# A change to a kernel

A Trainium2 kernel in raw Bass. Each change is traced through the code before it is run; then its result is given, and at the end why.

## The inputs

From the reference program:

~~~python
kernel_name = 'mk_adj_preln_d4_adj_r2_0abb9e'
~~~

The reference program's inputs, by name, type and shape:

~~~text
x: float32 [2048, 128]
adj: float32 [2048, 2048]
L0_gnn_W: float32 [128, 128]
L0_gnn_b: float32 [128]
L1_gnn_W1: float32 [64, 128]
L1_gnn_W2: float32 [64, 64]
L1_gnn_W3: float32 [64, 128]
L1_gnn_U1: float32 [2, 128, 128]
L1_gnn_U2: float32 [2, 128, 128]
L1_gnn_ln_g: float32 [128]
L1_gnn_ln_b: float32 [128]
L2_gnn_W: float32 [128, 128]
L3_gnn_weight: float32 [128, 128]
L3_gnn_bias: float32 [128]
~~~

## The kernel

This version passes the check below. Parts that the changes do not touch are left out, as marked.

~~~python
from contextlib import ExitStack, contextmanager
import numpy as np
import concourse.bass as bass
from concourse import mybir
ALU = mybir.AluOpType
ACT = mybir.ActivationFunctionType
AX = mybir.AxisListType
F32 = mybir.dt.float32
I32 = mybir.dt.int32
U8 = mybir.dt.uint8
P = 128
N = 2048
NT = N // P
DA = 64
BK = 512
G = BK // P
NB = NT // G
# ... lines 18 to 30 left out
UNIT = 2 * P
UNITS = N // UNIT
# ... lines 33 to 40 left out
MAXNORM = float(np.float32(1.0 - 1e-5))
CLIP = float(np.float32(1.0 - 1e-7))
ATANH_MAXNORM = 0.5 * float(np.log((1.0 + MAXNORM) / (1.0 - MAXNORM)))
TINY = 1e-15
W1T, W3T, W2T, U1T, U2T, L2WT, L3WT = 0, 1, 2, 3, 5, 7, 8
B0, LNG, LNB, B3 = 0, 1, 2, 3
class Steps:
    def __init__(self, eng, sem):
        self.eng, self.sem, self.base, self.n = eng, sem, 0, 0
    def put(self, ins):
        ins.then_inc(self.sem, 1)
        self.n += 1
    def wait(self, back=0):
        self.eng.wait_ge(self.sem, self.base + self.n - back)
# ... lines 55 to 61 left out
    def loop(self, i, trips, each):
        at = self.base + self.n
# ... lines 64 to 67 left out
def over(ap, shape):
    return ap.unsqueeze(2).to_broadcast(shape)
def gnn_kernel(nc, x, adj, W0, b0, W1, W2, W3, U1, U2, ln_g, ln_b, L2W, L3W, b3, out):
# ... lines 71 to 77 left out
    with ExitStack() as ctx:
# ... lines 79 to 82 left out
        AT = sb("AT", [P, UNITS, NT, UNIT])
        row = AT[:, :, :, :].rearrange("p u j c -> p (u j c)").rearrange("p (r n) -> p r n", n=N)
        EA = sb("EA", [P, G, N])
# ... lines 86 to 88 left out
        R = sb("R", [P, NT, P])
        XT = sb("XT", [P, N])
        XR = XT[:, :].rearrange("p (t c) -> p t c", c=P)
        keys = K[0:DA, :, :].rearrange("p t c -> p (t c)")
        wide_keys = K[:, :, :].rearrange("p t c -> p (t c)")
        ST = [sb(f"ST{i}", [P, BK]) for i in range(2)]
        T = sb("T", [P, G, P])
        WT = sb("WT", [P, 9, P])
        BC = sb("BC", [P, 4, P])
# ... lines 98 to 118 left out
        M = EA[:, 2, :].rearrange("p (t c) -> p t c", c=P)
        xs = EA[:, 1, 0:BK]
        hs = EA[:, 1, BK:2 * BK]
        U = EA[:, 0, :].rearrange("p (t c) -> p t c", c=P)
# ... lines 123 to 130 left out
        ex = sb("ex", [P, 2, 3 * NT])
        sm = sb("sm", [P, 6, G])
# ... lines 133 to 140 left out
        soft, num, den, pa, pb, ahead, seen8, after, f_old = [se[:, m, :] for m in range(9)]
# ... lines 142 to 165 left out
        hy = EA[:, 1, 2 * BK:2 * BK + 12 * NT].rearrange("p (m t) -> p m t", t=NT)
        sqj = EA[:, 3, 0:BK].rearrange("p (k c) -> p k c", c=P)
        hm = EA[:, 1, 2 * BK + 12 * NT:2 * BK + 13 * NT].bitcast(I32)
        PS = ctx.enter_context(nc.psum_tensor("PS", [P, 8, BK], F32))
        def bank(b):
            return PS[:, b, :]
        def halves(b):
            return PS[:, b, :].rearrange("p (a c) -> p a c", c=UNIT)
        def rows(b):
            return PS[:, b, :].rearrange("p (k c) -> p k c", c=P)
        names = """in_x in_small ident_ok expo_ok wt_t wt_ok nat_sum nat_act at_t at_out pw_in pw_out h_ready h_t h_st
            s_mm s_out nd_ok deg_t deg_s deg_d1 deg_d2 y_ok ps_mm ps_st ps_t ps_u ps_row ps_z z_dma
# ... lines 178 to 180 left out
            mx_mm mx_sb af_in af_out out_ok bc_dma root_ok z_summed h3_sq mx_sq
            sure_steps ksum_ok mean_mm mean_ok lnz_ok gap_ok guess_steps guess_ok
            cs_ok at_saved un_half un_st un_t un_row un_pr un_z th_ok sum_ok roots_ok fin_sq bias_ok h2_t h2_st hw_mm x2_ok zero_ok
            ln_steps ln_sq ln_var ln_pow ln_root ln_y ln_t ln_ts ln_x ln_x2 h2_act diag_ok"""
        (in_x, in_small, ident_ok, expo_ok, wt_t, wt_ok, nat_sum, nat_act, at_t, at_out, pw_in, pw_out,
         h_ready, h_t, h_st, s_mm, s_out, nd_ok, deg_t, deg_s, deg_d1, deg_d2, y_ok, ps_mm, ps_st,
# ... lines 187 to 189 left out
         m_mm, h2_ok, m_st, m_t, xc_ok, xc_t, xc_st, xc_mm, h3_ok, h3_t, h3_st, mx_mm, mx_sb, af_in,
         af_out, out_ok, bc_dma, root_ok, z_summed, h3_sq, mx_sq, sure_steps,
         ksum_ok, mean_mm, mean_ok, lnz_ok, gap_ok, guess_steps, guess_ok,
         cs_ok, at_saved, un_half, un_st, un_t, un_row, un_pr, un_z, th_ok, sum_ok, roots_ok, fin_sq, bias_ok, h2_t, h2_st, hw_mm, x2_ok, zero_ok,
# ... lines 194 to 199 left out
        out_done = [sem(f"out_done{i}") for i in range(2)]
        one_from = {"pe": (s_mm, h_t, ps_t, xc_mm, mx_mm, h3_t),
                    "act": (h_st, s_out, ps_st, mx_sb), "dve": (ps_row,)}
        def start_at_one(eng, name):
            for s in one_from[name]:
# ... lines 205 to 215 stand in the diff
            return (nat_in[t % G], 16 * (NB + 1 + t // G)) if t < RING else (nat_eb[t % G], 16)
        def turned_at(b, h):
            return bank(h if b == 0 else 4 + h)
        def summed_at(b, h):
            return bank(2 + h if b == 0 else 6 + h)
# ... lines 221 to 233 left out
        small = [(W0s, W0), (BC[:, B0, :], b0.unsqueeze(0).to_broadcast([P, P])), (raw[0:DA, 0, :], W1),
# ... lines 235 to 239 left out
        def _(sp):
# ... lines 241 to 244 left out
            for t in range(G, NT):
                done, count = row_sum_done(t - G)
                sp.wait_ge(at_t, 4 * (t - G + 1))
                sp.wait_ge(done, count)
                sp.dma_start(EA[:, t % G, :], adj_tiles[:, t, :]).then_inc(nat_in[t % G], 16)
            sp.wait_ge(deg_s, 1)
            sp.dma_start(deg_dram, ST[1][0:NT, 0:P]).then_inc(deg_d1, 16)
# ... lines 252 to 256 left out
            with sp.Fori(0, UNITS) as u:
                sp.dma_start(keep_at[:, bass.ds(u, 1), :, :], AT[:, bass.ds(u, 1), :, :]).then_inc(at_saved, 16)
# ... lines 259 to 270 left out
            def back(u):
                sp.dma_start(AT[:, u, :, :], keep_at[:, u, :, :]).then_inc(at_back[u // 2], 16)
# ... lines 273 to 279 left out
            for n, src in ((1, ln_g), (2, ln_b), (3, b3)):
                sp.dma_start(BC[:, n, :], src.unsqueeze(0).to_broadcast([P, P])).then_inc(bc_dma, 16)
            sp.wait_ge(kept_ok, 2 * NB - 1)
            for t in range(RING):
                if t >= G:
                    sp.wait_ge(m_mm, t - G + 1)
                natural_load(t)
            sp.wait_ge(kept_ok, 2 * NB)
            for t in range(RING, NT):
# ... lines 289 to 295 stand in the diff
            back(1)
            for b in range(NB):
                sp.wait_ge(out_ok, b + 1)
                sp.dma_start(out_rows[:, b * G:(b + 1) * G, :], kept_pos[b % 2]).then_inc(out_done[b % 2], 16)
            for q in range(2):
                sp.wait_ge(out_done[q], 16 * NB // 2)
        @block.gpsimd
        def _(pool):
# ... lines 304 to 307 left out
            pool.memset(ex[:, 0, :], -0.5).then_inc(expo_ok, 1)
            pool.memset(ex[:, 1, :], 0.5).then_inc(expo_ok, 1)
            pool.wait_ge(ident_ok, 1)
            pool.wait_ge(expo_ok, 2)
            def power(dst, src, e, n, count):
                pool.wait_ge(pw_in, count)
                pool.tensor_tensor(dst, src, ex[:, e, 0:n], ALU.pow).then_inc(pw_out, 1)
            with pool.Fori(0, NB) as i:
                power(sm[:, 3, :], sm[:, 2, :], 0, G, i + 1)
            n = NB
            power(Dn[:, :], rs[:, :], 0, NT, n + 1)
            power(ndr[:, :], nd[:, :], 0, NT, n + 2)
            n += 2
            def keys_zeroed(b, count):
                pool.wait_ge(x1_dma[b], 16)
                if count > 0:
                    pool.wait_ge(zero_ok, count)
# ... lines 325 to 327 left out
            pool.wait_ge(pw_out, n + NB - 1)
# ... lines 329 to 332 left out
            pool.memset(ST[1][DA:P, :], 0.0).then_inc(zero_ok, 1)
            pool.wait_ge(zero_ok, NB)
            power(sm[:, 3, :], sm[:, 2, :], 0, G, n + NB)
            n += NB
            pool.wait_ge(pw_out, n)
            keys_zeroed(NB - 1, NB)
            pool.wait_ge(zero_ok, NB + 1)
            power(esc[:, :], cs[:, :], 1, NT, n + 1)
            n += 1
            for gi in range(STEPS * NB):
# ... lines 343 to 345 left out
                pool.tensor_tensor(sZ[:, gi % 2, :], Z[:, gi % 2, :], ex[:, 1, 0:G], ALU.pow).then_inc(root_ok, 1)
# ... lines 347 to 349 left out
            pool.tensor_tensor(WT[:, U1T, :], ident[:, :], BC[:, LNG, :], ALU.mult).then_inc(diag_ok, 1)
            pool.wait_ge(diag_ok, 1)
            for i, (b, second) in enumerate(LN_ORDER):
                bt = slice(b * G, (b + 1) * G)
                pool.wait_ge(ln_sq, G * (i + 1))
                pool.tensor_scalar(nd[:, bt], nd[:, bt], 1.0 / P, LN_EPS, ALU.mult, ALU.add).then_inc(ln_var, 1)
                pool.wait_ge(ln_var, i + 1)
                pool.tensor_tensor(es[:, bt], nd[:, bt], ex[:, 0, 0:G], ALU.pow).then_inc(ln_pow, 1)
                pool.wait_ge(ln_pow, i + 1)
                pool.tensor_tensor(ri[:, bt], Dn[:, bt], es[:, bt], ALU.mult).then_inc(ln_root, 1)
                pool.wait_ge(ln_root, i + 1)
# ... lines 361 to 379 stand in the diff
                      1, 2 * G, n + 1 + b)
        @block.tensor
        def _(pe):
            def turn(dst, src):
                p = src.shape[0]
                return pe.transpose(dst, src, ident[0:p, 0:p])
            start_at_one(pe, "pe")
            pe.wait_ge(ident_ok, 1)
            with pe.Fori(0, NB) as i:
                for s in range(G):
# ... lines 390 to 403 left out
                    if s == 3:
# ... lines 405 to 407 left out
                        for k in range(4):
                            mm = pe.matmul(bank(1)[:, k * P:(k + 1) * P], ST[0][:, k * P:(k + 1) * P], W0s,
                                           start=True, stop=True)
                        mm.then_inc(s_mm, 1)
# ... lines 412 to 421 left out
            def first_rows(b):
                q = b % 2
                pe.wait_ge(ps_st, 1 + b + 1)
# ... lines 425 to 429 left out
            def unit_sums(u):
# ... lines 431 to 437 left out
                for j in range(NT):
                    if j % HALF == 0:
                        pe.wait_ge(slab_in[j // HALF], 16 * (u + 1))
                    mm = pe.matmul(bank(6)[:, 2 * P:4 * P], left[:, j, :], slab[:, j, :],
                                   start=(j == 0), stop=(j == NT - 1))
                    if j == HALF - 1:
                        mm.then_inc(un_half, 1)
# ... lines 445 to 448 left out
                mm.then_inc(un_half, 1)
            def unit_rows(u):
# ... lines 451 to 459 left out
                for k in range(2):
                    mm = pe.matmul(bank(7)[:, (2 + k) * P:(3 + k) * P], st[:, k * P:(k + 1) * P], WT[:, U1T + p, :],
                                   start=True, stop=True)
                mm.then_inc(un_pr, 1)
# ... lines 464 to 485 left out
            for b in range(NB):
                if b > 1:
                    pe.wait_ge(ps_st, 1 + b - 1)
                for j in range(NT):
                    if b == 0 and j % G == 0:
                        pe.wait_ge(y_ok, j // G + 1)
                    mm = pe.matmul(halves(4 + b % 2), R[:, j, :], AT[:, 2 * b:2 * b + 2, j, :],
# ... lines 493 to 497 left out
                mm.then_inc(ps_mm, 1)
# ... lines 499 to 504 left out
            def queries(step, g):
                src = XT if step == 0 else xaT
# ... lines 507 to 523 left out
            def means(step, g):
# ... lines 525 to 529 left out
                for k in range(G):
                    mm = pe.matmul(bank(6)[:, MEANS + G * (gi % 2) + k:MEANS + G * (gi % 2) + k + 1],
# ... lines 532 to 536 left out
            def logits(step, g, k):
# ... lines 538 to 547 left out
                for n in range(4):
                    mm = pe.matmul(bank(half(gi, k) + n), ST[1][:, k * P:(k + 1) * P],
# ... lines 550 to 558 left out
            def result_turned(step, g, k):
# ... lines 560 to 565 left out
                src = xa_rows[:, G * g + k, :] if step == 0 else T[:, k, :]
                turn(bank(7)[:, 0:P], src).then_inc(ex_turned, 1)
            def projected(step, g, k):
# ... lines 569 to 572 left out
                mm = pe.matmul(bank(7)[:, P:2 * P], ident[:, :], (hr if step == 0 else XR)[:, G * g + k, :],
                               start=False, stop=True)
                mm.then_inc(z_mm, 1)
            def attend(step, g, k, between=None):
# ... lines 577 to 594 left out
                def mults(b):
# ... lines 596 to 599 left out
                    for n in range(4):
                        j = 4 * b + n
                        mm = pe.matmul(bank(6)[:, 0:P], stg[b % 2][:, n * P:(n + 1) * P], left[:, j, :],
# ... lines 603 to 628 left out
            def rows_summed(b, h):
# ... lines 630 to 638 left out
                for k in range(2):
# ... lines 640 to 642 left out
                    mm = pe.matmul(to, ident[:, :], BC[:, LNB, :], start=False, stop=True)
                mm.then_inc(ln_x, 1)
            def multiplied(t):
                here, count = natural_in(t)
# ... lines 647 to 651 left out
                for n in range(4):
                    mm = pe.matmul(bank(n), hr[:, t, :], natural(t)[:, n * BK:(n + 1) * BK],
# ... lines 654 to 765 left out
            for n in range(NB):
                pe.wait_ge(m_st, n + 1)
                pe.wait_ge(h2_st, n + 1)
                for k in range(4):
                    mm = pe.matmul(bank(4 + n)[:, k * P:(k + 1) * P], ST[n % 2][:, k * P:(k + 1) * P],
                                   WT[:, L2WT, :], start=True, stop=True)
                mm.then_inc(m_t, 1)
            def own_part(b):
                for k in range(4):
                    mm = pe.matmul(bank(b)[:, k * P:(k + 1) * P], XT[:, (b * G + k) * P:(b * G + k + 1) * P],
                                   WT[:, L2WT, :], start=True, stop=True)
                mm.then_inc(hw_mm, 1)
            def combined(i, part):
                q = i % 2
                if part == 0:
                    pe.wait_ge(ps_st, 1 + NB + i + 1)
# ... lines 782 to 791 left out
                else:
                    pe.wait_ge(h3_st, 1 + i)
                    pe.wait_ge(mx_sb, 1 + i)
                    for k in range(4):
                        mm = pe.matmul(bank(2)[:, k * P:(k + 1) * P], hs[:, k * P:(k + 1) * P], WT[:, L3WT, :],
                                       start=True, stop=True)
                    mm.then_inc(mx_mm, 1)
            PARTS = {1: 0, 11: 1, 14: 2}
            for i in range(NB):
                b = ORDER[i]
                pe.wait_ge(ps_st, 1 + NB + i - 1)
                pe.wait_ge(at_back[b], 16 if b == NB - 1 else 32)
                for j in range(NT):
                    if i == 0 and j % G == 0:
                        pe.wait_ge(y_ok, NB + 1 + j // G)
                    mm = pe.matmul(halves(4 + i % 2), R[:, j, :], AT[:, 2 * b:2 * b + 2, j, :],
                                   start=(j == 0), stop=(j == NT - 1))
                    if i == 0 and j % G == G - 1:
                        own_part(ORDER[j // G])
                    if i > 0 and j in PARTS:
                        combined(i - 1, PARTS[j])
                mm.then_inc(ps_mm, 1)
            for part in range(3):
                combined(NB - 1, part)
            def last_rows(b):
                q = b % 2
                pe.wait_ge(ps_st, 1 + 2 * NB + b + 1)
                if b > 1:
                    pe.wait_ge(ps_row, 1 + 2 * NB + b - 1)
                    pe.wait_ge(fin_sq, G * (b - 1))
# ... lines 822 to 834 stand in the diff
            last_rows(NB - 1)
        @block.scalar
        def _(act):
            def settle():
                act.sem_inc(act_steps, 1)
            def copy(dst, src):
                return act.activation(dst, src, ACT.Copy)
            start_at_one(act, "act")
            act.preload_act_table_set("natural_log_exp_and_others")
            for dst, src in small:
                act.dma_start(dst, src).then_inc(in_small, 16)
            act.sem_inc(at_out, 4)
            row_junk = ST[1][:, :].bitcast(U8)
            for i in range(NB):
                for s in range(G):
                    t = i * G + s
                    if summed_by_act(t):
                        done, count = row_sum_done(t)
                        act.wait_ge(nat_in[s], 16 * (i + 1))
                        if count > 1:
                            act.wait_ge(done, count - 1)
                        act.activation(row_junk, EA[:, s, :], ACT.Copy, accum_out=nd[:, t:t + 1]).then_inc(done, 1)
                    for b in range(4):
                        act.wait_ge(at_t, 4 * t + b + 1)
                        settle()
                        copy(AT[:, bass.ds(2 * i + s // 2, 1), 4 * b:4 * b + 4, s % 2 * P:s % 2 * P + P]
                             .rearrange("p u j c -> p (u j) c"), rows(4 + b)).then_inc(at_out, 1)
                    if s == 2:
                        act.wait_ge(h_t, 1 + i + 1)
                        act.wait_ge(s_mm, 1 + i)
                        copy(ST[0][:, :], bank(0)).then_inc(h_st, 1)
                    if s == 3:
                        act.wait_ge(s_mm, 1 + i + 1)
                        settle()
                        copy(R[:, blk_tiles(i), :], rows(1)).then_inc(s_out, 1)
            act.wait_ge(wt_t, 1)
            copy(WT[:, 0, 0:DA], bank(4)[:, 0:DA]).then_inc(wt_ok, 1)
            copy(WT[:, 1, 0:DA], bank(4)[:, P:P + DA]).then_inc(wt_ok, 1)
            copy(WT[0:DA, 2, 0:DA], bank(4)[0:DA, 2 * P:2 * P + DA]).then_inc(wt_ok, 1)
            copy(WT[:, 3, :], bank(4)[:, 3 * P:4 * P]).then_inc(wt_ok, 1)
            copy(WT[:, 4:8, :], rows(5)).then_inc(wt_ok, 1)
            copy(WT[:, 8, :], bank(6)[:, 0:P]).then_inc(wt_ok, 1)
            act.wait_ge(deg_t, 1)
            copy(ST[1][0:NT, 0:P], bank(2)[0:NT, 0:P]).then_inc(deg_s, 1)
# ... lines 879 to 884 left out
            def first_out(b):
                act.wait_ge(ps_mm, b + 1)
                act.wait_ge(ps_t, 1 + b - 1)
                copy(ST[b % 2][:, :], bank(4 + b % 2)).then_inc(ps_st, 1)
            def hr_turned(b):
                act.wait_ge(h_t, 1 + NB + b + 1)
                copy(XT[:, b * BK:(b + 1) * BK], bank(b)).then_inc(h_st, 1)
# ... lines 892 to 906 left out
            copy(ST[0][0:DA, :], bank(7)[0:DA, :]).then_inc(t1_out, 1)
# ... lines 908 to 910 left out
            copy(ST[1][0:DA, :], bank(7)[0:DA, :]).then_inc(q_out, 1)
# ... lines 912 to 917 left out
            def queries(step, g):
                gi = NB * step + g
                act.wait_ge(t1_mm, gi + 1)
                copy(ST[0][0:DA, :], bank(7)[0:DA, :]).then_inc(t1_out, 1)
                act.wait_ge(q_mm, gi + 1)
                copy(ST[1][0:DA, :], bank(7)[0:DA, :]).then_inc(q_out, 1)
            def unit_sums(u):
# ... lines 925 to 927 left out
                copy(unit_st[u % 2], bank(6)[:, 2 * P:4 * P]).then_inc(un_st, 1)
            def unit_rows(u):
                p, c = u // UNITS, u % UNITS
                if p == 0:
                    act.wait_ge(un_t, u + 1)
                    for k in range(2):
                        j = 2 * c + k
                        o = act.activation(Xf[:, j, :], bank(6)[:, (2 + k) * P:(3 + k) * P], ACT.Copy,
                                           scale=ri[:, j:j + 1])
                    o.then_inc(un_row, 1)
                act.wait_ge(un_pr, u + 1)
                for k in range(2):
                    j = 2 * c + k
                    o = act.activation((R if p == 0 else XR)[:, j, :], bank(7)[:, (2 + k) * P:(3 + k) * P], ACT.Copy,
                                       scale=ri[:, j:j + 1])
# ... lines 943 to 946 left out
            def exponential(step, g, k):
# ... lines 948 to 956 left out
                act.activation(E[:, k, :], PS[:, b:b + 4, :].rearrange("p a b -> p (a b)"), ACT.Exp,
                               bias=negmax[:, g % 2, k:k + 1],
                               accum_out=Z[:, g % 2, k:k + 1]).then_inc(exp_ok, 1)
                if k == G - 1:
                    act.wait_ge(exp_ok, G * gi + G)
                    act.activation(lnz, Z[:, g % 2, :], ACT.Ln, scale=1.0 / N).then_inc(lnz_ok, 1)
            def guess(step, g):
                gi = NB * step + g
                act.wait_ge(gap_ok, gi + 1)
                act.activation(width, gap, ACT.Ln, scale=2.0).then_inc(guess_steps, 1)
                act.wait_ge(guess_steps, 2 * gi + 1)
                act.activation(width, width, ACT.Exp, scale=0.5).then_inc(guess_steps, 1)
# ... lines 969 to 985 left out
            def attend(step, g, k, between=None):
                gi = NB * step + g
                def result_out(k):
                    c = G * gi + k
                    act.wait_ge(ex_turned, c + 1)
                    dst = xaT[:, (G * g + k) * P:(G * g + k + 1) * P] if step == 0 else xa2T[:, k * P:(k + 1) * P]
# ... lines 992 to 1000 left out
                for b in range(4):
# ... lines 1002 to 1005 left out
                    copy(stg[b % 2], bank(4 + b % 2)).then_inc(e_copied, 1)
# ... lines 1007 to 1011 left out
                dst = xa_rows[:, G * g + k, :] if step == 0 else T[:, k, :]
                act.activation(dst, bank(6)[:, 0:P], ACT.Copy, scale=rS[:, g % 2, k:k + 1]).then_inc(ex_ok, 1)
# ... lines 1014 to 1016 left out
            def squared_rows(b, src):
                bt = slice(b * G, (b + 1) * G)
# ... lines 1019 to 1034 left out
            def turned_out(b, h):
# ... lines 1036 to 1038 left out
                copy(ST[0][:, 2 * h * P:2 * (h + 1) * P], turned_at(b, h)[:, 0:2 * P]).then_inc(ln_ts, 1)
# ... lines 1040 to 1136 left out
            for b in range(NB):
                act.wait_ge(h2_t, b + 1)
                copy(XT[:, b * BK:(b + 1) * BK], bank(4 + b)).then_inc(h2_st, 1)
            for n in range(NB):
                act.wait_ge(m_mm, NT)
# ... lines 1142 to 1149 stand in the diff
                    act.wait_ge(h3_t, 1 + c + 1)
                    act.wait_ge(mx_mm, 1 + c)
                    copy(hs, bank(1)).then_inc(h3_st, 1)
                    for k in range(G):
# ... lines 1154 to 1159 stand in the diff
                    copy(ST[i % 2][:, :], bank(4 + i % 2)).then_inc(ps_st, 1)
                if i > 0:
                    act.wait_ge(mx_mm, 1 + c + 1)
                    act.wait_ge(h3_sq, (c + 1) * G)
                    for k in range(G):
                        act.activation(sqj[:, k, :], rows(2)[:, k, :], ACT.Square,
# ... lines 1166 to 1192 stand in the diff
            v = Steps(dve, dve_steps)
            GP = [P, G, P]
            def tt(o, x0, x1, op):
                return dve.tensor_tensor(o, x0, x1, op)
            def ts(o, x0, s1, op1, s2=None, op2=None):
                return dve.tensor_scalar(o, x0, s1, s2, op1, op2) if op2 is not None else \
                    dve.tensor_scalar(o, x0, s1, None, op1)
            def stt(o, x0, s, op0, x1, op1, **k):
                return dve.scalar_tensor_tensor(out=o, in0=x0, scalar=s, in1=x1, op0=op0, op1=op1, **k)
            def total(o, x0, op=ALU.add):
                return dve.tensor_reduce(o, x0, AX.X, op)
            def squares(c, sq):
                for k in range(G):
                    v.put(stt(sq[:, k, :], c[:, k, :], 1.0, ALU.mult, c[:, k, :], ALU.mult,
                              accum_out=sm[:, 0, k:k + 1]))
                v.wait()
                ts(sm[:, 2, :], sm[:, 0, :], 1.0 / P, ALU.mult, LN_EPS, ALU.add).then_inc(pw_in, 1)
            def scaled(dst, c, count):
                dve.wait_ge(pw_out, count)
                for k in range(G):
                    v.put(ts(dst[:, k, :], c[:, k, :], sm[:, 3, k:k + 1], ALU.mult, 0.0, ALU.max))
                v.wait()
                dve.sem_inc(h_ready, 1)
# ... lines 1216 to 1237 left out
            for done, count in (row_sum_done(NT - 2), row_sum_done(NT - 1)):
                dve.wait_ge(done, count)
            dve.sem_inc(nd_ok, 1)
            v(ts(rs[:, :], nd[:, :], 1.0, ALU.add))
            dve.sem_inc(pw_in, 2)
            v(dve.reciprocal(ri[:, :], rs[:, :]))
            n = NB + 2
            dve.wait_ge(pw_out, n - 1)
            dve.wait_ge(s_out, 1 + NB)
            for b in range(NB):
                Rb = R[:, b * G:(b + 1) * G, :]
                tt(Rb, Rb, over(Dn[:, b * G:(b + 1) * G], GP), ALU.mult).then_inc(y_ok, 1)
            dve.wait_ge(s_mm, 1 + NB)
            dve.wait_ge(y_ok, NB)
# ... lines 1252 to 1268 left out
            for b in range(NB):
# ... lines 1270 to 1274 left out
                v.wait()
                dve.sem_inc(ps_row, 1)
# ... lines 1277 to 1279 left out
                v.wait()
                dve.sem_inc(x1_ok, 1)
# ... lines 1282 to 1287 left out
            def edge_degrees():
# ... lines 1289 to 1291 left out
                dve.sem_inc(cs_ok, 1)
                tt(cs[:, :], cs[:, :], es[:, :], ALU.mult).then_inc(pw_in, 1)
# ... lines 1294 to 1372 left out
            class Dyn:
# ... lines 1374 to 1376 left out
                def put(self, ins):
                    ins.then_inc(self.sem, 1)
                    self.n += 1
                def wait(self, back=0):
                    dve.wait_ge(self.sem, self.at + (self.n - back))
# ... lines 1382 to 1613 left out
            def group(E, gi, left):
# ... lines 1615 to 1627 left out
                for k in range(G):
# ... lines 1629 to 1631 left out
                    v.wait()
# ... lines 1633 to 1640 left out
                    if k == 2 and left > 0:
                        guess_first(gi + 1)
                        dve.sem_inc(th_ok, 1)
                if left > 1:
                    logit_mean(gi + 2)
                v.wait()
                v.put(total(seen8, tops[0][:, :, TOP - 1:SETS * TOP:TOP], ALU.max))
                for m in range(WINDOW // TOP):
                    if m > 0:
# ... lines 1650 to 1652 left out
                        v.wait()
                    for k in range(G):
                        v.put(dve.max(L[:, k, m * TOP:(m + 1) * TOP], tops[m % 2][:, k, :]))
                    v.wait()
                crossing_checked(q)
                doubtful()
                if left > 0:
                    surplus_below(nq, gi + 1, 0)
                    first_step(nq)
                    dve.sem_inc(th_ok, 1)
# ... lines 1663 to 1667 left out
                with dve.If(dve.snap(more[0])):
                    v.wait()
# ... lines 1670 to 1676 left out
                v.wait()
                v(ts(Sk[:, :], Sk[:, :], 1e-12, ALU.max))
                dve.reciprocal(rS[:, gi % 2, :], Sk[:, :]).then_inc(kept_ok, 1)
                if left > 0:
# ... lines 1681 to 1683 left out
                    v.wait()
# ... lines 1685 to 1704 left out
            def mean_of():
                v.wait()
                v(ts(sm[:, 1, :], sm[:, 0, :], 1.0 / P, ALU.mult))
            def squared(x0, scratch, q):
# ... lines 1709 to 1711 left out
                v.wait()
                v(ts(sm[:, 2 + 2 * q, :], sm[:, 0, :], 1.0 / P, ALU.mult, LN_EPS, ALU.add))
                dve.sem_inc(pw_in, 1)
# ... lines 1715 to 1721 left out
            def norm_c(b):
                dve.wait_ge(pw_out, n + 1)
                for t in range(b * G, (b + 1) * G):
                    v.put(stt(R[:, t, :], R[:, t, :], sm[:, 3, t % G:t % G + 1], ALU.mult, BC[:, LNG, :], ALU.mult))
                v.wait()
# ... lines 1727 to 1730 left out
                v(tt(hr[:, tiles(b), :], K[:, tiles(b), :], over(sm[:, 1, :], GP), ALU.subtract))
                squared(hr[:, tiles(b), :], sq[1], 1)
            def norm_d(b):
                dve.wait_ge(pw_out, n + 2)
                for t in range(b * G, (b + 1) * G):
                    v.put(ts(hr[:, t, :], hr[:, t, :], sm[:, 5, t % G:t % G + 1], ALU.mult, 0.0, ALU.max))
                v.wait()
                dve.sem_inc(h2_ok, 1)
# ... lines 1739 to 1742 left out
            for b in range(NB):
                dve.wait_ge(m_t, b + 1)
                v(tt(R[:, tiles(b), :], rows(4 + b), over(esc[:, tiles(b)], GP), ALU.mult))
                dve.sem_inc(y_ok, 1)
            for i in range(NB):
                b = ORDER[i]
                dve.wait_ge(hw_mm, i + 1)
                v(stt(K[:, tiles(b), :], rows(b), 1.0 / 9.0, ALU.mult, K[:, tiles(b), :], ALU.add))
                dve.sem_inc(x2_ok, 1)
            Ub = U[:, 0:G, :]
            v(tt(Ub[:, 0, :], BC[:, B3, :], BC[:, B3, :], ALU.mult))
            v(total(mxv[:, 0:1], Ub[:, 0, :]))
            v(dve.tensor_copy(hy[:, 2, :], mxv[:, 0:1].to_broadcast([P, NT])))
            dve.sem_inc(bias_ok, 1)
            mb = es
# ... lines 1758 to 1764 stand in the diff
                for k in range(G):
                    t = b * G + k
                    v.put(stt(K[:, t, :], rows(6)[:, k, :], ndr[:, t:t + 1], ALU.mult, K[:, t, :], ALU.add,
                              accum_out=sm[:, 0, k:k + 1]))
                mean_of()
                dve.sem_inc(ps_row, 1)
# ... lines 1771 to 1773 left out
                v(tt(h3[:, :, :], K[:, tiles(b), :], over(sm[:, 1, :], GP), ALU.subtract))
                squared(h3, Ub, 0)
                dve.wait_ge(pw_out, n + 1 + i)
                for k in range(G):
                    v.put(ts(h3[:, k, :], h3[:, k, :], sm[:, 3, k:k + 1], ALU.mult, 0.0, ALU.max))
                v.wait()
                dve.sem_inc(h3_ok, 1)
                if i > 0:
# ... lines 1782 to 1861 stand in the diff
                r = kept_pos[q]
                dve.wait_ge(ps_t, 1 + 2 * NB + b + 1)
                if b > 1:
                    dve.wait_ge(out_done[q], 16 * (b // 2))
                v(ts(r, rows(6 + q), 0.0, ALU.max))
                dve.sem_inc(ps_row, 1)
                for k in range(G):
                    v.put(stt(Ub[:, k, :], r[:, k, :], 1.0, ALU.mult, r[:, k, :], ALU.mult,
                              accum_out=sm[:, 1, k:k + 1]))
                v.wait()
                dve.sem_inc(pw_in, 1)
                dve.wait_ge(pw_out, n + 1 + b)
                v(ts(sm[:, 2:4, :], sm[:, 2:4, :], TINY, ALU.max))
                v.put(ts(sm[:, 4, :], sm[:, 2, :], ATANH_MAXNORM, ALU.min))
                v(dve.reciprocal(sm[:, 2, :], sm[:, 2, :]))
                v(tt(sm[:, 2, :], sm[:, 2, :], sm[:, 4, :], ALU.mult))
                v(tt(sm[:, 4, :], sm[:, 2, :], sm[:, 3, :], ALU.mult))
                v(ts(sm[:, 4, :], sm[:, 4, :], TINY, ALU.max))
                dve.sem_inc(af_in, 1)
                v(dve.reciprocal(sm[:, 3, :], sm[:, 4, :]))
                v(tt(sm[:, 2, :], sm[:, 2, :], sm[:, 3, :], ALU.mult))
                dve.wait_ge(af_out, 6 + b)
                v(ts(sm[:, 5, :], sm[:, 5, :], MAXNORM, ALU.min))
                v(tt(sm[:, 2, :], sm[:, 2, :], sm[:, 5, :], ALU.mult))
                for k in range(G):
                    v.put(stt(r[:, k, :], r[:, k, :], sm[:, 2, k:k + 1], ALU.mult, K[:, b * G + k, :], ALU.add))
                v.wait()
                dve.sem_inc(out_ok, 1)
_INS = ['x', 'adj', 'L0_gnn_W', 'L0_gnn_b', 'L1_gnn_W1', 'L1_gnn_W2', 'L1_gnn_W3', 'L1_gnn_U1', 'L1_gnn_U2',
        'L1_gnn_ln_g', 'L1_gnn_ln_b', 'L2_gnn_W', 'L3_gnn_weight', 'L3_gnn_bias']
# ... lines 1892 to 1906 left out
~~~

## The check

Each version is built for the chip and then run in the instruction-level simulator with its race detector on. The run must end, and the outputs must be finite and agree with the reference within bounds. A version can fail by a data race, a semaphore race, a deadlock, NaN or inf, wrong values, a read of memory that it has not written, or a refusal by the build. The simulator fills memory that was never written with NaN and refuses most reads of bytes that still belong to an earlier tile.

## Change 1, to the kernel above

~~~diff
--- before.py
+++ after.py
@@ -205,11 +205,14 @@
                 eng.sem_inc(s, 1)
         BOTH = (0, NB)
         MEANS = P
-        LN_ROOTS = 3 * NB + 5
+        LN_ROOTS = 3 * NB + 6
         AHEAD_BLOCKS = NB - 1
         RING = G * AHEAD_BLOCKS
         LN_ORDER = ((0, 0), (0, 1), (1, 0), (1, 1), (2, 0), (2, 1))
-        ORDER = (1, 2, 3, 0)
+        ORDER = (2, 3, 1, 0)
+        FRONT = (NT // 2, NT)
+        REAR = (0, NT // 2)
+        FINAL = (4, 5, 0, 3)
         def natural(t):
             return EA[:, t % G, :] if t < RING else EB[:, t % G, :]
         def natural_in(t):
@@ -289,7 +292,7 @@
                 natural_load(t)
             back(5)
             sp.wait_ge(z_ok, 2 * NT)
-            for u in (3, 2, 4, 6):
+            for u in (4, 6, 3, 2):
                 back(u)
             sp.wait_ge(m_mm, NT)
             back(0)
@@ -361,19 +364,29 @@
             for q in range(2):
                 power(sm[:, 3 + 2 * q, :], sm[:, 2 + 2 * q, :], 0, G, n + 1 + q)
             n += 2
-            with pool.Fori(0, NB) as i:
-                power(sm[:, 3, :], sm[:, 2, :], 0, G, n + 1 + i)
-            n += NB
-            pool.wait_ge(bias_ok, 1)
-            pool.tensor_tensor(hy[:, 5, :], hy[:, 2, :], ex[:, 1, 0:NT], ALU.pow).then_inc(roots_ok, 1)
-            for c0, c1, done in ((G, NT, NT - G), (0, G, NT)):
+            def roots(cols, done):
+                c0, c1 = cols
                 pool.wait_ge(h3_sq, done)
                 pool.wait_ge(mx_sq, done)
                 pool.tensor_tensor(hy[:, 3:5, c0:c1], hy[:, 0:2, c0:c1],
-                                   ex[:, 1, 0:2 * (c1 - c0)].rearrange("p (a b) -> p a b", a=2), ALU.pow)\
-                    .then_inc(roots_ok, 1)
-            power(hy[:, 3, :], hy[:, 0, :], 1, NT, n + 1)
-            n += 1
+                                   ex[:, 1, 0:NT].rearrange("p (a b) -> p a b", a=2), ALU.pow).then_inc(roots_ok, 1)
+            def inner_root(cols, count):
+                power(hy[:, 3, cols[0]:cols[1]], hy[:, 0, cols[0]:cols[1]], 1, NT // 2, count)
+            for i in range(NB - 1):
+                power(sm[:, 3, :], sm[:, 2, :], 0, G, n + 1 + i)
+            pool.wait_ge(bias_ok, 1)
+            pool.tensor_tensor(hy[:, 5, :], hy[:, 2, :], ex[:, 1, 0:NT], ALU.pow).then_inc(roots_ok, 1)
+            pool.wait_ge(roots_ok, 1)
+            roots(FRONT, NT // 2)
+            pool.wait_ge(roots_ok, 2)
+            power(sm[:, 3, :], sm[:, 2, :], 0, G, n + NB)
+            n += NB
+            inner_root(FRONT, n + 1)
+            pool.wait_ge(pw_out, n + 1)
+            roots(REAR, NT)
+            pool.wait_ge(roots_ok, 3)
+            inner_root(REAR, n + 2)
+            n += 2
             for b in range(NB):
                 pool.wait_ge(fin_sq, G * (b + 1))
                 power(sm[:, 2:4, :].rearrange("p a b -> p (a b)"), sm[:, 0:2, :].rearrange("p a b -> p (a b)"),
@@ -822,13 +835,19 @@
                 for k in range(4):
                     tr = turn(bank(6 + q)[:, k * P:(k + 1) * P], ST[q][:, k * P:(k + 1) * P])
                 tr.then_inc(ps_t, 1)
+            pe.wait_ge(ps_st, 1 + 2 * NB)
             for b in range(NB):
-                pe.wait_ge(ps_st, 1 + 2 * NB + b - 1)
-                for j in range(NT):
-                    if j % G == 0:
-                        pe.wait_ge(y_ok, 2 * NB + 1 + j // G)
-                    mm = pe.matmul(halves(4 + b % 2), XR[:, j, :], AT[:, 2 * b:2 * b + 2, j, :],
-                                   start=(j == 0), stop=(j == NT - 1))
+                for j in range(*FRONT):
+                    if b == 0 and j % G == 0:
+                        pe.wait_ge(y_ok, 2 * NB + 1 + (j - FRONT[0]) // G)
+                    pe.matmul(halves(FINAL[b]), XR[:, j, :], AT[:, 2 * b:2 * b + 2, j, :],
+                              start=(j == FRONT[0]), stop=False)
+            for b in range(NB):
+                for j in range(*REAR):
+                    if b == 0:
+                        pe.wait_ge(y_ok, 3 * NB - (0 if j < G else 1))
+                    mm = pe.matmul(halves(FINAL[b]), XR[:, j, :], AT[:, 2 * b:2 * b + 2, j, :],
+                                   start=False, stop=(j == REAR[1] - 1))
                     if b > 0 and j == 3:
                         last_rows(b - 1)
                 mm.then_inc(ps_mm, 1)
@@ -1142,8 +1161,20 @@
                 if n > 1:
                     act.wait_ge(m_t, n - 1)
                 copy(ST[n % 2][:, :], bank(n)).then_inc(m_st, 1)
+            def function(dst, src, f, n, **k):
+                act.wait_ge(af_in, n)
+                act.activation(dst, src, f, **k).then_inc(af_out, 1)
+            def logs(cols, n):
+                at = slice(*cols)
+                function(hy[:, 8, at], hy[:, 7, at], ACT.Ln, n, bias=1.0)
+                function(hy[:, 9, at], hy[:, 7, at], ACT.Ln, n, scale=-1.0, bias=1.0)
+            def tanhs(cols, n):
+                at = slice(*cols)
+                function(hy[:, 9:11, at], hy[:, 7:9, at], ACT.Tanh, n)
             act.wait_ge(m_t, NB)
             for i in range(NB + 1):
+                if i == NB - 1:
+                    logs(FRONT, 1)
                 if i > 0:
                     c = i - 1
                     b = ORDER[c]
@@ -1154,6 +1185,8 @@
                         act.activation(sqj[:, k, :], h3_rows[c % 2][:, k, :], ACT.Square,
                                        accum_out=hy[:, 0, b * G + k:b * G + k + 1])\
                            .then_inc(h3_sq, 1)
+                if i == NB - 1:
+                    tanhs(FRONT, 2)
                 if i < NB:
                     act.wait_ge(ps_mm, NB + i + 1)
                     act.wait_ge(ps_t, 1 + NB + i - 1)
@@ -1166,27 +1199,22 @@
                                        accum_out=hy[:, 1, b * G + k:b * G + k + 1]).then_inc(mx_sq, 1)
                     copy(M[:, b * G:(b + 1) * G, :], rows(2)).then_inc(mx_sb, 1)
                     act.wait_ge(mx_sq, (c + 1) * G)
-            def function(dst, src, f, n, **k):
-                act.wait_ge(af_in, n)
-                act.activation(dst, src, f, **k).then_inc(af_out, 1)
-            def logs(n):
-                function(hy[:, 8, :], hy[:, 7, :], ACT.Ln, n, bias=1.0)
-                function(hy[:, 9, :], hy[:, 7, :], ACT.Ln, n, scale=-1.0, bias=1.0)
-            logs(1)
-            function(hy[:, 9:11, :], hy[:, 7:9, :], ACT.Tanh, 2)
-            logs(3)
+            logs(FRONT, 3)
+            logs(REAR, 4)
+            tanhs(REAR, 5)
+            logs(REAR, 6)
             for b in range(NB):
                 q = b % 2
                 act.wait_ge(ps_mm, 2 * NB + b + 1)
                 act.wait_ge(ps_t, 1 + 2 * NB + b - 1)
-                copy(ST[q][:, :], bank(4 + q)).then_inc(ps_st, 1)
+                copy(ST[q][:, :], bank(FINAL[b])).then_inc(ps_st, 1)
                 act.wait_ge(ps_row, 1 + 2 * NB + b + 1)
                 if b > 0:
                     act.wait_ge(pw_out, LN_ROOTS + 1 + b)
                 for k in range(G):
                     act.activation(sqj[:, k, :], rows(6 + q)[:, k, :], ACT.Square,
                                    accum_out=sm[:, 0, k:k + 1]).then_inc(fin_sq, 1)
-                function(sm[:, 5, :], sm[:, 4, :], ACT.Tanh, 4 + b)
+                function(sm[:, 5, :], sm[:, 4, :], ACT.Tanh, 7 + b)
                 act.wait_ge(fin_sq, G * (b + 1))
         @block.vector
         def _(dve):
@@ -1758,7 +1786,92 @@
             def with_bias(b):
                 v(tt(Ub, M[:, tiles(b), :], BC[:, B3, :].unsqueeze(1).to_broadcast(GP), ALU.mult))
                 v(total(mb[:, tiles(b)], Ub))
+            def h_(cols, m, k=None):
+                return hy[:, m, cols[0]:cols[1]] if k is None else hy[:, m:k, cols[0]:cols[1]]
+            def artanh(cols, outs, between):
+                def h(m):
+                    return h_(cols, m)
+                mask = hm[:, cols[0]:cols[1]]
+                dve.sem_inc(af_in, 1)
+                v(tt(h(10), h(7), h(7), ALU.mult))
+                v(ts(h(11), h(10), 1.0 / 11, ALU.mult))
+                for c in (9, 7, 5, 3):
+                    v(stt(h(11), h(11), 1.0 / c, ALU.add, h(10), ALU.mult))
+                v.put(ts(mask, h(7), 0.25, ALU.is_ge))
+                v(stt(h(11), h(11), 1.0, ALU.add, h(7), ALU.mult))
+                between()
+                dve.wait_ge(af_out, outs)
+                v(tt(h(8), h(8), h(9), ALU.subtract))
+                v(ts(h(8), h(8), 0.5, ALU.mult))
+                v(dve.copy_predicated(h(11), mask, h(8)))
+            def hyper_first(cols, roots, outs):
+                def h(m, k=None):
+                    return h_(cols, m, k)
+                def inverses():
+                    for m in range(3):
+                        v.put(dve.reciprocal(h(m), h(3 + m)))
+                    if cols == REAR:
+                        dve.wait_ge(mx_sb, 1 + NB)
+                        with_bias(ORDER[NB - 1])
+                    v.wait()
+                dve.wait_ge(roots_ok, roots)
+                v(ts(h(3, 6), h(3, 6), TINY, ALU.max))
+                v(ts(h(7), h(3), CLIP, ALU.min))
+                artanh(cols, outs + 2, inverses)
+                v.put(dve.tensor_copy(h(8), h(5)))
+                v(tt(h(7), h(11), h(4), ALU.mult))
+                v(tt(h(7), h(7), h(0), ALU.mult))
+                dve.sem_inc(af_in, 1)
+            def hyper_second(cols, outs, count):
+                def h(m, k=None):
+                    return h_(cols, m, k)
+                dve.wait_ge(af_out, outs + 3)
+                v(ts(h(9, 11), h(9, 11), MAXNORM, ALU.min))
+                v.put(tt(h(7), h(1), h(9), ALU.mult))
+                v.put(tt(h(8), h(2), h(10), ALU.mult))
+                v.wait()
+                v.put(tt(h(0, 2), h(9, 11), h(9, 11), ALU.mult))
+                v(tt(h(2), mb[:, cols[0]:cols[1]], h(7), ALU.mult))
+                v(tt(h(2), h(2), h(8), ALU.mult))
+                v.put(tt(h(5), h(0), h(1), ALU.mult))
+                v(ts(h(3), h(2), 2.0, ALU.mult, 1.0, ALU.add))
+                v.put(ts(h(6), h(0), -1.0, ALU.mult, 1.0, ALU.add))
+                v.put(tt(h(4), h(3), h(1), ALU.add))
+                v(tt(h(5), h(5), h(3), ALU.add))
+                v(ts(h(5), h(5), TINY, ALU.max))
+                v(dve.reciprocal(h(5), h(5)))
+                v.put(tt(h(4), h(4), h(5), ALU.mult))
+                v(tt(h(6), h(6), h(5), ALU.mult))
+                v.put(tt(h(9), h(4), h(0), ALU.mult))
+                v.put(tt(h(10), h(6), h(2), ALU.mult))
+                v.put(tt(h(11), h(6), h(1), ALU.mult))
+                v.wait()
+                v.put(stt(h(9), h(10), 2.0, ALU.mult, h(9), ALU.add))
+                v(tt(h(11), h(11), h(6), ALU.mult))
+                v(tt(h(9), h(9), h(4), ALU.mult))
+                v(tt(h(9), h(9), h(11), ALU.add))
+                v(ts(h(0), h(9), 0.0, ALU.max))
+                dve.sem_inc(pw_in, 1)
+                v.put(tt(h(4), h(4), h(7), ALU.mult))
+                v(tt(h(6), h(6), h(8), ALU.mult))
+                dve.wait_ge(pw_out, count)
+                v(ts(h(3), h(3), TINY, ALU.max))
+                v(ts(h(7), h(3), MAXNORM, ALU.min))
+                artanh(cols, outs + 5, lambda: v(dve.reciprocal(h(0), h(3))))
+                v(tt(h(11), h(11), h(0), ALU.mult))
+                v.put(tt(h(4), h(4), h(11), ALU.mult))
+                v(tt(h(6), h(6), h(11), ALU.mult))
+            b3_all = BC[:, B3, :].unsqueeze(1).to_broadcast(GP)
+            def tangents(b):
+                bt = slice(b * G, (b + 1) * G)
+                v(tt(Ub, b3_all, over(hy[:, 6, bt], GP), ALU.mult))
+                for t in range(b * G, (b + 1) * G):
+                    v.put(stt(XR[:, t, :], M[:, t, :], hy[:, 4, t:t + 1], ALU.mult, Ub[:, t % G, :], ALU.add))
+                v.wait()
+                dve.sem_inc(y_ok, 1)
             for i in range(NB):
+                if i == NB - 1:
+                    hyper_first(FRONT, 2, 0)
                 b = ORDER[i]
                 h3 = h3_rows[i % 2]
                 dve.wait_ge(ps_t, 1 + NB + i + 1)
@@ -1782,80 +1895,14 @@
                     dve.wait_ge(mx_sb, 1 + i)
                     with_bias(ORDER[i - 1])
             n += NB
-            ALL = [P, NT, P]
-            def h_(m, k=None):
-                return hy[:, m, :] if k is None else hy[:, m:k, :]
-            def artanh(outs, between):
-                dve.sem_inc(af_in, 1)
-                v(tt(h_(10), h_(7), h_(7), ALU.mult))
-                v(ts(h_(11), h_(10), 1.0 / 11, ALU.mult))
-                for c in (9, 7, 5, 3):
-                    v(stt(h_(11), h_(11), 1.0 / c, ALU.add, h_(10), ALU.mult))
-                v.put(ts(hm[:, :], h_(7), 0.25, ALU.is_ge))
-                v(stt(h_(11), h_(11), 1.0, ALU.add, h_(7), ALU.mult))
-                between()
-                dve.wait_ge(af_out, outs)
-                v(tt(h_(8), h_(8), h_(9), ALU.subtract))
-                v(ts(h_(8), h_(8), 0.5, ALU.mult))
-                v(dve.copy_predicated(h_(11), hm[:, :], h_(8)))
-            def inverses():
-                for m in range(3):
-                    v.put(dve.reciprocal(h_(m), h_(3 + m)))
-                dve.wait_ge(mx_sb, 1 + NB)
-                with_bias(ORDER[NB - 1])
-            dve.wait_ge(roots_ok, 3)
-            v(ts(h_(3, 6), h_(3, 6), TINY, ALU.max))
-            v(ts(h_(7), h_(3), CLIP, ALU.min))
-            artanh(2, inverses)
-            v.put(dve.tensor_copy(h_(8), h_(5)))
-            v(tt(h_(7), h_(11), h_(4), ALU.mult))
-            v(tt(h_(7), h_(7), h_(0), ALU.mult))
-            dve.sem_inc(af_in, 1)
-            dve.wait_ge(af_out, 3)
-            v(ts(h_(9, 11), h_(9, 11), MAXNORM, ALU.min))
-            v.put(tt(h_(7), h_(1), h_(9), ALU.mult))
-            v.put(tt(h_(8), h_(2), h_(10), ALU.mult))
-            v.wait()
-            v.put(tt(h_(0, 2), h_(9, 11), h_(9, 11), ALU.mult))
-            v(tt(h_(2), mb[:, :], h_(7), ALU.mult))
-            v(tt(h_(2), h_(2), h_(8), ALU.mult))
-            v.put(tt(h_(5), h_(0), h_(1), ALU.mult))
-            v(ts(h_(3), h_(2), 2.0, ALU.mult, 1.0, ALU.add))
-            v.put(ts(h_(6), h_(0), -1.0, ALU.mult, 1.0, ALU.add))
-            v.put(tt(h_(4), h_(3), h_(1), ALU.add))
-            v(tt(h_(5), h_(5), h_(3), ALU.add))
-            v(ts(h_(5), h_(5), TINY, ALU.max))
-            v(dve.reciprocal(h_(5), h_(5)))
-            v.put(tt(h_(4), h_(4), h_(5), ALU.mult))
-            v(tt(h_(6), h_(6), h_(5), ALU.mult))
-            v.put(tt(h_(9), h_(4), h_(0), ALU.mult))
-            v.put(tt(h_(10), h_(6), h_(2), ALU.mult))
-            v.put(tt(h_(11), h_(6), h_(1), ALU.mult))
-            v.wait()
-            v.put(stt(h_(9), h_(10), 2.0, ALU.mult, h_(9), ALU.add))
-            v(tt(h_(11), h_(11), h_(6), ALU.mult))
-            v(tt(h_(9), h_(9), h_(4), ALU.mult))
-            v(tt(h_(9), h_(9), h_(11), ALU.add))
-            v(ts(h_(0), h_(9), 0.0, ALU.max))
-            dve.sem_inc(pw_in, 1)
-            n += 1
-            v.put(tt(h_(4), h_(4), h_(7), ALU.mult))
-            v(tt(h_(6), h_(6), h_(8), ALU.mult))
-            dve.wait_ge(pw_out, n)
-            v(ts(h_(3), h_(3), TINY, ALU.max))
-            v(ts(h_(7), h_(3), MAXNORM, ALU.min))
-            artanh(5, lambda: v(dve.reciprocal(h_(0), h_(3))))
-            v(tt(h_(11), h_(11), h_(0), ALU.mult))
-            v.put(tt(h_(4), h_(4), h_(11), ALU.mult))
-            v(tt(h_(6), h_(6), h_(11), ALU.mult))
-            b3_all = BC[:, B3, :].unsqueeze(1).to_broadcast(GP)
-            for b in range(NB):
-                bt = slice(b * G, (b + 1) * G)
-                v(tt(U[:, bt, :], b3_all, over(hy[:, 6, bt], GP), ALU.mult))
-                for t in range(b * G, (b + 1) * G):
-                    v.put(stt(XR[:, t, :], M[:, t, :], hy[:, 4, t:t + 1], ALU.mult, U[:, t, :], ALU.add))
-                v.wait()
-                dve.sem_inc(y_ok, 1)
+            hyper_second(FRONT, 0, n + 1)
+            tangents(2)
+            tangents(3)
+            hyper_first(REAR, 3, 5)
+            hyper_second(REAR, 5, n + 2)
+            n += 2
+            tangents(1)
+            tangents(0)
             v.wait()
             for b in range(NB):
                 q = b % 2
~~~

### Trace

1. Hunks in order.
 - Constants: `LN_ROOTS` 17 to 18, `ORDER` (2,3,1,0), `FRONT` (8,16), `REAR` (0,8), `FINAL` banks (4,5,0,3).
 - SP: order of `back(u)`, semaphores `at_back`.
 - Pool: roots split by column half; `roots_ok`, `pw_in`, `pw_out`, `hy`.
 - PE: final product in two passes over four banks; `y_ok`, `ps_st`, `ps_mm`.
 - ACT: `logs` and `tanhs` by half, three calls before the end of the loop; `af_in`, `af_out`; the final copy reads `bank(FINAL[b])`; the final tanh waits `7 + b`.
 - DVE: `hyper_first`, `hyper_second`, `tangents`; slices of `hy`, `hm`, `Ub`, `XR`; `y_ok` order.

2. Do the reloads still meet PE's waits? `at_back[u // 2]`: u=5 and 4 bring `at_back[2]` to 32, u=6 brings `at_back[3]` to 16, u=3 and 2 bring `at_back[1]` to 32, u=0 and 1 bring `at_back[0]` to 32. PE waits 16 for block 3 and 32 otherwise. Each wait is for the full total of its own semaphore, so an overlap of two DMAs does no harm. The four moved calls sit under the same `z_ok` wait.

3. `own_part` now fills banks 2,3,1,0. All four were read into ST before `m_st` 4. Could `combined` overwrite bank 1 or 2 before DVE adds the own part? Some of its lines are left out, but the turned h3 needs DVE's h3 work, which follows the whole `x2_ok` loop in DVE's program, and the product in bank 2 waits `h3_st`. ORDER does not alter that.

4. Pool and DVE at the split.
 - DVE i=0,1,2 raise `pw_in` three times, and Pool serves three powers.
 - `roots(FRONT, 8)` needs `h3_sq` 8 and `mx_sq` 8. ACT supplies these for c=0,1, which are blocks 2 and 3, columns 8 to 15, exactly FRONT.
 - DVE at i=3 waits `roots_ok` 2 (hy[5], then FRONT). ACT reaches `mx_sq` 8 at the end of its i=2, before `logs(FRONT, 1)`.
 - PE's `combined(1, 2)`, which that needs, runs in PE's i=2 trip. No cycle.
 - The `roots` shapes are [P,2,8] on both inputs.

5. Can ACT at i=3 lock with DVE? `logs` waits `af_in` 1, raised by DVE at the start of `artanh`. `tanhs(FRONT, 2)` waits 2, raised at the end of `hyper_first`, which after `af_in` 1 needs `af_out` 2 only. The c=2 work between them needs `h3_ok` from DVE's i=2, already given. PE's last trip gets its `h3_st` before the tanh. DVE then enters i=3 and receives `ps_t` once ACT copies bank 5. The chain moves.

6. `pw` counts. After the loop DVE and Pool both hold n = 3*NB+5 = 17. FRONT's inner root is 18, REAR's 19, and both add 2. The final powers are 20+b. ACT for b>0 waits `LN_ROOTS + 1 + b` = 19+b, which is the power of b-1; that protects sm[:,0]. Consistent.

7. Slices of `hy`. ACT accumulates c=2,3 into rows 0 and 1, columns 0 to 7, while DVE works on columns 8 to 15: disjoint bytes. Row 5 is written whole by Pool before `roots_ok` 1, and REAR's part survives. `mb` for blocks 2,3 comes from `with_bias` at i=1,2. Block 1 comes at i=3, and block 0 in REAR's `inverses` after `mx_sb` 5. Every column has a writer before its read.

8. Final PE product. `ps_st` 9 means that banks 4 and 5 have been read. Banks 0 and 3 held own parts that DVE read before its loop, and `y_ok` 9 follows that. The tangents arrive as 2,3,1,0: `y_ok` 9,10,11,12. j=8 waits 9, j=12 waits 10, j=0 to 3 wait 12, j=4 to 7 wait 11. Are four open accumulations safe? By the Trainium skill's PSUM page a start flag clears one bank's bits over the quadrants written, and these are four different banks; the transposes of `last_rows` go to 6 and 7. The sums survive.

9. ACT and DVE through `af_in`. FRONT raises 1,2,3 and REAR 4,5,6. ACT waits 1,2,3,4,5,6, then `7 + b` in the final stage. Matched.

10. `af_out` totals. Each `logs` adds 2 and each `tanhs` adds 1. FRONT: 2, 3, 5. REAR: 7, 8, 10. DVE's waits in the halves are 2, 3, 5, then 7, 8, 10, matching `outs + 2`, `outs + 3`, `outs + 5`. The final stage's `function(sm[:, 5, :], sm[:, 4, :], ACT.Tanh, 7 + b)` therefore produces 11, 12, 13, 14.

11. What does DVE wait for there? The printed line past the last hunk is unchanged: `dve.wait_ge(af_out, 6 + b)`. Before the change the total was 2+1+2 = 5, so 6+b named that tanh. Now b=0 asks for 6, b=1 for 7, b=3 for 9, all below the 10 that DVE has already awaited in `hyper_second(REAR, 5, ...)`. Each passes at once.

12. Does another edge order the tanh? For b=0 DVE raises `af_in` to 7, runs `reciprocal` and `tt` on sm[:,3] and sm[:,2], passes the stale wait, then issues `v(ts(sm[:, 5, :], sm[:, 5, :], MAXNORM, ALU.min))`. ACT's tanh writes sm[:,5,:] after `af_in` 7, and only its own increment to 11 would tell DVE. The `pw_out` wait comes before `af_in`, and `ps_t` belongs to an earlier part of the block. DVE's read and write of sm[:,5] and ACT's write have no order between them. The Trainium skill's overview says that engines run in parallel and synchronise only through semaphores, so DVE may take the stale norm root left in sm[:,5]. sm[:,5] was written earlier by `norm_d`'s power, so this is not an unwritten read.

13. Weighing. The split, banks, `pw` counts and `y_ok` order hold, and no cycle was found. The unchanged `6 + b` leaves the tanh result unordered on every schedule, from b=0. Wrong values could follow, but the race detector is expected to meet the unordered pair on sm[:,5] first. The forecast is a data race.

Verdict before the run: it fails with a data race (chance of passing: 3 in 100).

### Result

The version failed with a data race.

~~~text
RaceCondition: Single-core race (core 0)
READ(sm) without proper synchronization with prior op WRITE(sm) which is Activation instruction #724, but this READ is only synchronized with Activation instructions through #723.
Prior Instruction I-5158 : ACT Activation wait:S[af_in]>=7 out=[dt.float32@sm_set+20:[[24, 128], [1, 4]]] in=[dt.float32@sm_set+16:[[24, 128], [1, 4]], 0, 1, 0] func=ActivationFunctionType.Tanh  update:S[af_out]++1
Current Instruction I-11863 : DVE TensorScalarPtr wait:S[af_out]>=6 out=[dt.float32@sm_set+20:[[24, 128], [1, 4]]] in=[dt.float32@sm_set+20:[[24, 128], [1, 4]], 0.9999899864196777] op0=AluOpType.min reverse0=False op1=AluOpType.bypass reverse1=False apply_transpose=False is_tensor_scalar_addr=False is_scalar_tensor_tensor=False is_tensor_tensor_scan=False negate_second_output=False  update:S[dve_steps]++1
~~~

## Trying a fix

Steps 11 and 12 found it. ACT instruction #724, waiting `af_in` 7, is the b=0 Tanh that brings `af_out` to 11; the DVE TensorScalarPtr on sm row 5 waits only for 6. The wait has to name 11 + b.

~~~diff
--- before.py
+++ after.py
@@ -1928,5 +1928,5 @@
                 v(dve.reciprocal(sm[:, 3, :], sm[:, 4, :]))
                 v(tt(sm[:, 2, :], sm[:, 2, :], sm[:, 3, :], ALU.mult))
-                dve.wait_ge(af_out, 6 + b)
+                dve.wait_ge(af_out, 11 + b)
                 v(ts(sm[:, 5, :], sm[:, 5, :], MAXNORM, ALU.min))
                 v(tt(sm[:, 2, :], sm[:, 2, :], sm[:, 5, :], ALU.mult))
~~~

The two halves leave `af_out` at 10, so 11 + b is reached exactly by the final tanh of block b. That tanh needs `af_in` 7 + b, which DVE raises before this wait, so no cycle arises; the next tanh is ordered after it. The last count is 14, which ACT supplies. The race stood in the final block loop, so earlier stages had run; what remains is the later blocks and the values, which the first fault may have hidden. Chance of passing: 91 in 100.

The patched version passed the check.

The run confirms that `af_out` reaches 11 + b for each block without a deadlock, and that the outputs agree with the reference; the patched version was not run on a chip. The patch cures the fault: each clamp of `sm[:, 5, :]` now follows its own tanh. It adds no order beyond that need and gives up no part of the change. The printed code shows no other wait on `af_out` to mend.

## Why change 1 failed

The deciding rule is the code's counting: a wait for at least a count orders only what is needed to reach that count. Before the change the hyper stage added 2 + 1 + 2 = 5 to `af_out`, so `6 + b` named block b's tanh and protected the clamp.

A chip could be harmed too: the Trainium skill's architecture page says that engines run in parallel and synchronise only through semaphores. DVE could scale the output by a stale value. No chip run shows it (not run).

The trace in hindsight. The forecast of a data race was right, and by the reported cause. Steps 10, 11 and 12 decided it, and they hold.

The pass of the patched version, which differs only in `11 + b`, settles for the simulator the doubts closed in steps 2 to 9: reload order, bank reuse, the `pw_out` counts, the `hy` halves and the four open accumulations. Step 3 leaned partly on left-out lines of `combined`. No second fault showed.

To carry over. When a change makes a stage run twice or otherwise alters the number of increments on a shared semaphore, recount every later absolute wait on it, on both sides of the handshake, including waits in lines the diff leaves alone; on a semaphore that is not reset or lowered in between, a wait for a count that the same engine has already awaited adds no order.
